# A change to a kernel

A Trainium2 kernel in raw Bass. Each change is traced through the code before it is run; then its result is given, and at the end why.

## The inputs

From the reference program:

~~~python
kernel_name = 'mk_metaformer_d2_conv_nchw128_r4_c515b0'
~~~

The reference program's inputs, by name, type and shape:

~~~text
x: float32 [4, 32, 28, 28]
L0_conv_w_shift1: float32 [32, 32, 1, 1]
L0_conv_w_add1: float32 [32, 32, 1, 1]
L0_conv_bn1_gamma: float32 [32]
L0_conv_bn1_beta: float32 [32]
L0_conv_bn1_mean: float32 [32]
L0_conv_bn1_var: float32 [32]
L0_conv_w_shift2: float32 [32, 32, 3, 3]
L0_conv_w_add2: float32 [32, 32, 3, 3]
L0_conv_bn2_gamma: float32 [32]
L0_conv_bn2_beta: float32 [32]
L0_conv_bn2_mean: float32 [32]
L0_conv_bn2_var: float32 [32]
L0_ffn_ffn_w1: float32 [33, 19, 32, 128]
L0_ffn_ffn_b1: float32 [33, 19, 128]
L0_ffn_ffn_w2: float32 [33, 19, 128, 32]
L0_ffn_ffn_b2: float32 [33, 19, 32]
L0_ffn_wq: float32 [33, 19, 32, 32]
L0_ffn_wk: float32 [33, 19, 32, 32]
L0_ffn_wv: float32 [33, 19, 32, 32]
L0_ffn_wo: float32 [33, 19, 32, 32]
L0_ffn_attn_mask: bool [33, 19]
L0_ffn_ffn_mask: bool [33, 19]
L1_conv_w1: float32 [32, 32, 3, 3]
L1_conv_b1: float32 [32]
L1_conv_w2: float32 [32, 32, 3, 3]
L1_conv_b2: float32 [32]
L1_conv_s_in: float32 [1]
L1_conv_s_a1: float32 [1]
L1_conv_s_a2: float32 [1]
L1_ffn_sigma: float32 [16]
L1_ffn_phi: float32 [1024, 16]
L1_ffn_M_u: float32 [4, 3, 32, 32]
L1_ffn_M_phi_plus: float32 [4, 16, 32, 32]
L1_ffn_M_phi_minus: float32 [4, 16, 32, 32]
L1_ffn_log_weights: float32 [4]
L1_ffn_gumbel: float32 [4]
~~~

## The kernel

This version passes the check below. Parts that the changes do not touch are left out, as marked.

~~~python
from contextlib import ExitStack, contextmanager
import concourse.bass as bass
from concourse import mybir
F32 = mybir.dt.float32
BF16 = mybir.dt.bfloat16
I32 = mybir.dt.int32
U32 = mybir.dt.uint32
U8 = mybir.dt.uint8
ALU = mybir.AluOpType
ACT = mybir.ActivationFunctionType
AX = mybir.AxisListType
ds = bass.ds
P = 128
NIMG, C, SIDE = 4, 32, 28
T = SIDE * SIDE
QU = T // 4
HT = T // 2
# ... lines 18 to 20 left out
NB, NOPS, HID = 33, 19, 128
STEPS = (3, 4, 3)
WARM = dict(inputs=4, means=1, deviations=4, choice=8, weights=8, exponentials=5, sums=2)
OPW = 1024
# ... lines 25 to 30 stand in the diff
SEGS = [(0, 49, 3), (49, 98, 2), (98, 196, 1), (196, 392, 0)]
PC = dict(g=0, be=2, mu=4, va=6, cb=8, sc=10, lw=13, gu=17, sg=21, n=25)
_c, CC = 0, {}
for _n, _w in (("bones", 128), ("vsel", 32), ("spread", 512), ("eps5", 1), ("eps6", 1), ("head", 0), ("ident", 128), ("nident", 128), ("sel1", 256), ("sel2", 256), ("corr", 128),
               ("perm", 128), ("zero", 128), ("ones", 128), ("dsel", 128), ("dmask", 1),
# ... lines 36 to 61 left out
def build(nc, x, par, con, ws1, wa1c, wa1r, ws2, wa2c, wa2r, amt, fmt, fwa, fwb, aw,
          cw1, cw2, phe, pho, mpp, mpm, mu, out):
    with ExitStack() as ctx:
        def sb(name, shape, dt=F32):
            return ctx.enter_context(nc.sbuf_tensor(name, shape, dt))
        def sem(name):
            return ctx.enter_context(nc.semaphore(name))
        PS = ctx.enter_context(nc.psum_tensor("PS", [P, 8, 512], F32))
        X = sb("X", [P, T]); XN = sb("XN", [P, T])
        TMP = sb("TMP", [P, NIMG * PS_ * PS_])
        XC, SQ, SD, RS = (TMP[:, n * T:n * T + T] for n in range(4))
        SDC = sb("SDC", [P, QU]); RSC = sb("RSC", [P, QU]); Y1 = sb("Y1", [P, T])
        H1P = sb("H1P", [P, PADF]); S2P = sb("S2P", [P, PADF])
        Y2R = TMP[:, :].rearrange("p (b t) -> p b t", b=NIMG)
        X1 = sb("X1", [P, T]); HSUM = sb("H", [P, PS_ * SIDE]); H = HSUM[:, 0:T]
        pool_ = sb("pool_", [P, 2 * NQ * T + NK * (NPH + 1)])
# ... lines 78 to 84 stand in the diff
        QZ = sb("QZ", [P, 4, T])
        Y1R = QZ
        PAR = sb("PAR", [P, PC["n"]]); CON = sb("CON", [P, CC["n"]])
        WS1 = sb("WS1", [P, P]); DMK = sb("DMK", [P, 1]); CORRN = sb("CORRN", [P, C])
        WA1 = sb("WA1", [P, CQ]); WA1R = sb("WA1R", [P, C])
        WS2 = sb("WS2", [P, 9, P]); WA2 = sb("WA2", [P, 9 * CQ]); WA2R = sb("WA2R", [P, 9 * C])
        BN = sb("BN", [P, 24])
        AMT = sb("AMT", [P, NOPS * NB], U8); FMT = sb("FMT", [P, NOPS * NB], U8)
        AMF = HSUM[:, 0:NOPS * NB]; KEYT = sb("KEYT", [P, NOPS * NB])
        LOOK = sb("LOOK", [P, NOPS * NB]); NEXT = sb("NEXT", [P, NOPS]); CAND = sb("CAND", [P, NOPS]); MX8 = sb("MX8", [P, 8])
        KMAX = sb("KMAX", [P, 1]); PREV = sb("PREV", [P, 1])
# ... lines 96 to 107 stand in the diff
        WS1N = CQ2[:, 0:2 * C].bitcast(F32)
        WS2N = CQ1[:, 0:9 * 2 * C].bitcast(F32).rearrange("p (k m) -> p k m", k=9)
        NMG = sb("NMG", [P, 1])
        WMX = sb("WMX", [P, 2]); WRW = sb("WRW", [P, 2]); QS = sb("QS", [P, 24])
        MPP = sb("MPP", [P, 4, P]); MPM = sb("MPM", [P, 4, P]); MSC = sb("MSC", [P, 4, P])
        ASEG = sb("ASEG", [P, 2, 4, P]); MUR = sb("MUR", [P, 4, 96]); MUS = sb("MUS", [P, 4, 96])
        MUB = sb("MUB", [P, 12, P]); WSM = sb("WSM", [P, 48]); WIX = sb("WIX", [P, 8], U32)
        UPZ = CW1[:, 0:2 + 1024]
        URV = CW2[:, 0:1024]
        def con_(name, w=None, rows=P):
            a = CC[name]
            return CON[0:rows, a:a + (w or P)]
        def par_(name, i=0, w=1):
            return PAR[:, PC[name] + i:PC[name] + i + w]
        def half(ap, h):
            return ap[:, h * HT:(h + 1) * HT]
        def quarter(ap, q):
            return ap[:, q * QU:(q + 1) * QU]
        def rows(ap, h, dh=0, dw=0):
            v = ap[:, 0:PS_ * PS_].rearrange("p (a b) -> p a b", a=PS_)
# ... lines 128 to 135 stand in the diff
        def inner(b0, h, n=2):
            v = Y2R.rearrange("p b (r c) -> p b r c", r=PS_)
            return v[:, b0:b0 + n, 1 + h * HROWS:1 + h * HROWS + HROWS, 1:1 + SIDE]
        def grid(ap):
            return ap.rearrange("p (a b) -> p a b", b=SIDE)
        SEL = {True: con_("sel1", 256).rearrange("p (c m) -> p c m", c=CQ),
               False: con_("sel2", 256).rearrange("p (c m) -> p c m", c=CQ)}
        def by_image(src, n, c0=0, w=None):
            return [(slice(32 * b, 32 * b + 32), bass.AP(src.tensor, c0 + 8 * n * b, [[32 * n, 4], [n, 8], [1, w or n]])) for b in range(NIMG)]
        s = {n: sem(n) for n in (
            "sp_woke idle_src corr_in ws_rep x_low_in x_in par_in con_in wa1_in w_a_in sum_in mask_in ws2_in cw_in strip_in mst_in "
            "ln_mean ln_cent ln_sq ln_var ln_sd ln_rs ln_bc ln_out con_head "
# ... lines 148 to 155 stand in the diff
        ctx.enter_context(nc.allow_non_contiguous_dma("weights' rows are short"))
        block = ctx.enter_context(nc.Block())
        @block.sync
        def _(sp):
            sp.dma_start(half(X, 0), half(x, 0)).then_inc(s["x_in"], 16)
# ... lines 161 to 186 left out
            sp.wait_ge(s["adder_done"], 2)
# ... lines 188 to 195 left out
            with active_steps(sp, code) as c:
# ... lines 197 to 199 left out
                with sp.If((c & 1) > 0):
                    sp.dma_start(W4R[:, :, :].rearrange("p i m -> p (i m)"),
                                 aw[ds(w, 1), :, :].broadcast_to([NIMG, C, 4 * C])).then_inc(s["att_w"], 16)
                    sp.nop()
                with sp.If((c & 2) > 0):
                    sp.dma_start(W1R[:, :],
                                 fwa[ds(w, 1), :, :].broadcast_to([NIMG, C, HID + 1])).then_inc(s["ffn_wa"], 16)
                    sp.dma_start(W2S[:, :], fwb[ds(w, 1), :, :].rearrange("a h d -> (a h) d")).then_inc(s["ffn_wb"], 16)
# ... lines 208 to 215 left out
            sp.dma_start(out, Y1[:, :]).then_inc(s["stored"], 16)
            sp.wait_ge(s["stored"], 16)
        @block.gpsimd
        def _(g):
            hd = CC["head"]
            g.dma_start(CON[:, 0:hd], con[:, 0:hd]).then_inc(s["con_head"], 16)
            g.dma_start(CON[:, hd:], con[:, hd:]).then_inc(s["con_in"], 16)
# ... lines 223 to 225 left out
            g.tensor_copy(WS1[:, :].rearrange("p (n m) -> p n m", n=4),
                          WS1N.unsqueeze(1).to_broadcast([P, 4, C])).then_inc(s["ws_rep"], 1)
            g.wait_ge(s["con_in"], 16)
            g.tensor_copy(CORRN[0:C, :].rearrange("p (a c) -> p a c", a=4),
                          con_("corr").rearrange("p (a b c) -> p a b c", a=4, b=NIMG)[0:C, :, 0, :]).then_inc(s["corr_in"], 1)
            g.wait_ge(s["ws2_in"], 256)
# ... lines 232 to 246 stand in the diff
            g.memset(UPZ, 0.0).then_inc(s["zeroed"], 1)
            g.memset(URV, 0.0).then_inc(s["zeroed"], 1)
        @block.scalar
        def _(a):
            def norm(k, eps):
                for h in range(2):
                    a.wait_ge(s["ln_cent"], 2 * k + h + 1)
                    a.activation(half(SQ, h), half(XC, h), ACT.Square).then_inc(s["ln_sq"], 1)
                a.wait_ge(s["ln_var"], k + 1)
                a.activation(SDC[:, :], bank(2, QU), ACT.Sqrt, bias=con_(eps, 1)).then_inc(s["ln_sd"], 1)
            a.dma_start(half(X, 1), half(x, 1)).then_inc(s["x_low_in"], 16)
            a.wait_ge(s["par_in"], 80)
            a.wait_ge(s["con_head"], 16)
            a.activation(BN[:, 0:2], par_("va", 0, 2), ACT.Sqrt, bias=con_("eps5", 1)).then_inc(s["bn_sd"], 1)
            a.activation(WSM[:, 36:40], par_("sg", 0, 4), ACT.Sqrt).then_inc(s["sg_ready"], 1)
            a.wait_ge(s["sg_ready"], 1)
            a.activation(WSM[:, 40:44], WSM[:, 36:40], ACT.Sqrt).then_inc(s["sg_ready"], 1)
            norm(0, "eps6")
            for h in range(2):
                a.wait_ge(s["c1_done"], h + 1)
                a.activation(Y1R[:, 0:2, h * HT:h * HT + HT], PS[:, 4 - 4 * h:6 - 4 * h, 0:HT], ACT.Copy).then_inc(s["y1_ready"], 1)
            a.wait_ge(s["y1_ready"], 4)
            a.wait_ge(s["wa1_in"], 32)
            for g in range(CQ):
                if ON_ACT[g]:
                    if g >= RG:
                        a.wait_ge(s["ring_free"], g - RG + 1)
                    a.activation(RING[:, g % RG, :, :], Y1R[:, :, :], ACT.Abs, bias=WA1[:, g:g + 1],
                                 scale=-1.0).then_inc(s["act_unit"], 1)
            a.wait_ge(s["adder_done"], 1)
            a.wait_ge(s["bn_ready"], 1)
            a.wait_ge(s["pads"], 1)
            for h in range(2):
                a.activation(rows(H1P, h, 1, 1), grid(bank(6 + h)), ACT.Relu, bias=BN[:, 10:11],
                             scale=BN[:, 8:9]).then_inc(s["h1_ready"], 1)
            a.wait_ge(s["w_chain"], 2)
            a.activation(WSM[:, 8:12], WSM[:, 4:8], ACT.Exp, accum_out=WSM[:, 12:13]).then_inc(s["wexp"], 1)
            a.activation(WSM[:, 44:45], con_("eps6", 1), ACT.Sqrt)
            a.wait_ge(s["pads"], 6)
            a.wait_ge(s["c2_done"], 1)
            for c in range(2):
                a.activation(inner(0, 0, 4)[64 * c:64 * c + 64], PS[0:64, 0:4, 0:HT].rearrange("p b (r c) -> p b r c", r=HROWS),
                             ACT.Copy).then_inc(s["y2_ready"], 1)
            a.wait_ge(s["y2_ready"], 4)
            a.wait_ge(s["w_a_in"], 64)
            for n in range(9 * CQ):
                g = CQ + n
                if n == CQ:
                    for h in range(2):
                        a.wait_ge(s["s2_done"], h + 1)
# ... lines 297 to 303 stand in the diff
                if n in (63, 66):
                    i = (n - 63) // 3
                    a.wait_ge(s["cq_chain"], 2 * i + 2)
                    a.activation((CQ1, CQ2)[i][:, :], (CW1, CW2)[i][:, :], ACT.Identity, bias=NMG[:, 0:1]).then_inc(s["cq_done"], 1)
                if ON_ACT[g]:
                    a.wait_ge(s["ring_free"], g - RG + 1)
                    a.activation(RING[:, g % RG, :, :].rearrange("p b (r c) -> p b r c", r=SIDE), window(n // CQ), ACT.Abs,
                                 bias=WA2[:, n:n + 1], scale=-1.0).then_inc(s["act_unit"], 1)
            a.wait_ge(s["adder_done"], 2)
            for h in range(2):
                a.activation(half(SQ, h), bank(6 + h), ACT.Relu, bias=BN[:, 11:12], scale=BN[:, 9:10]).then_inc(s["h2_ready"], 1)
# ... lines 315 to 319 left out
            a.reg_mov(na, 0); a.reg_mov(nf, 0)
            chosen = a.alloc_register("a_chosen")
            a.reg_mov(chosen, 1)
            with active_steps(a, code) as c:
# ... lines 324 to 364 stand in the diff
                    a.activation(WSM[:, 44:45], con_("eps6", 1), ACT.Relu)
                    a.wait_ge(s["ffn_wa"], k * 16 + 16)
                    a.wait_ge(s["ffn_wb"], k * 16 + 16)
                    for u in range(0, 8, 2):
                        a.wait_ge(s["ffn_h1"], k * 8 + (u + 1))
                        a.activation(HIDT[:, u, :], bank(u), ACT.Relu, bias=B1S).then_inc(s["hid_act"], 1)
                    a.wait_ge(s["ffn_out"], k * 2 + 1)
                    a.activation(half(H, 0), bank(0), ACT.Identity, bias=B2S).then_inc(s["ffn_h"], 1)
# ... lines 373 to 378 left out
            a.activation(WSM[:, 44:45], con_("eps6", 1), ACT.Sqrt)
            norm(2, "eps6")
            for i in range(2):
                for h in range(2):
                    a.wait_ge(s["cc_done"], 2 * i + h + 1)
# ... lines 384 to 390 stand in the diff
                a.activation(URV[:, 1024 - lo - HT:1024 - lo], UPZ[:, 2 + lo + HT - 1:2 + lo - 1:-1],
                             ACT.Copy).then_inc(s["urv_ready"], 1)
            a.wait_ge(s["ut_done"], 1)
            a.activation(UT[:, 0:4, :], PS[:, 4, 0:512].rearrange("p (i m) -> p i m", i=4), ACT.Copy).then_inc(s["ut_ready"], 1)
            for u in range(0, 64, 2):
# ... lines 396 to 398 left out
                a.activation(UEV[:, u % 8, :], bank(u % 6), ACT.Copy).then_inc(s["uev_act"], 1)
        @block.vector
        def _(v):
# ... lines 402 to 408 left out
            def batch_norms():
                v.wait_ge(s["sum_in"], 16 * 12)
                v.tensor_reduce(BN[:, 2:3], WA1R[:, :], AX.X, ALU.add)
                bl(v.tensor_reduce(BN[:, 3:4], WA2R[:, :], AX.X, ALU.add))
                v.wait_ge(s["bn_sd"], 1)
                bl(v.reciprocal(BN[:, 4:6], BN[:, 0:2]))
# ... lines 415 to 419 left out
                v.tensor_tensor(BN[:, 10:12], BN[:, 14:16], par_("be", 0, 2), ALU.add).then_inc(s["bn_ready"], 1)
            def norm(k, src, dst, dst_free=None):
                for h in range(2):
                    v.wait_ge(s["ln_mean"], 2 * k + h + 1)
                    v.tensor_tensor(half(XC, h), half(src, h), bank(h), ALU.subtract).then_inc(s["ln_cent"], 1)
                v.wait_ge(s["ln_sd"], k + 1)
                v.reciprocal(RSC[:, :], SDC[:, :]).then_inc(s["ln_rs"], 1)
                for h in range(2):
                    v.wait_ge(s["ln_bc"], 2 * k + h + 1)
                    v.tensor_tensor(dst(h), half(XC, h), bank(h), ALU.mult).then_inc(s["ln_out"], 1)
# ... lines 430 to 435 left out
            v.memset(XC[:, 0:QU], 0.0).then_inc(s["idle_src"], 1)
            v.wait_ge(s["par_in"], 80)
            wl(v.tensor_tensor(WSM[:, 0:4], par_("lw", 0, 4), par_("gu", 0, 4), ALU.add))
            v.tensor_reduce(WSM[:, 13:14], WSM[:, 0:4], AX.X, ALU.max).then_inc(s["bn_chain"], 1)
# ... lines 440 to 442 left out
            v.memset(WSM[:, 16:24], -1.0).then_inc(s["bn_chain"], 1)
# ... lines 444 to 447 left out
            for h in range(2):
                v.wait_ge(s["c1_done"], h + 1)
                v.tensor_copy(Y1R[:, 2:4, h * HT:h * HT + HT], PS[:, 6 - 4 * h:8 - 4 * h, 0:HT]).then_inc(s["y1_ready"], 1)
# ... lines 451 to 463 left out
            def look_ahead():
                v.tensor_tensor(lk, b4, PREV[0:1, :].unsqueeze(2).to_broadcast([1, NOPS, NB]), ALU.is_lt)
                v.drain()
                v.tensor_tensor(lk, lk, kt, ALU.mult)
                v.drain()
                v.tensor_reduce(NEXT[0:1, :], lk, AX.X, ALU.max)
                v.drain()
                v.tensor_tensor(NEXT[0:1, :], NEXT[0:1, :], con_("opw", NOPS, 1), ALU.add)
                v.drain()
            def past():
                v.tensor_single_scalar(PINT[0:1, :], KINT[0:1, :], OPW - 4, ALU.bitwise_and)
                v.drain()
                v.tensor_copy(PREV[0:1, :], PINT[0:1, :])
                v.drain()
# ... lines 478 to 486 left out
            v.tensor_tensor(WSM[:, 24:28], WSM[:, 32:36], WSM[:, 16:20], ALU.add).then_inc(s["w_soft"], 1)
# ... lines 488 to 493 left out
            def widest():
                v.wait_ge(s["wmx_rows"], 1)
                v.tensor_reduce(WRW[0:1, :], PS[0:1, 0, 0:256].rearrange("p (a b) -> p a b", a=2), AX.X, ALU.max).then_inc(s["wmx_row"], 1)
            def scales():
                v.wait_ge(s["wmx_bc"], 1)
                ql(v.tensor_scalar(QS[:, 0:2], PS[:, 1, 0:2], 1.0 / 127.0, None, ALU.mult))
                v.reciprocal(QS[:, 2:4], QS[:, 0:2]).then_inc(s["q_sc"], 1)
# ... lines 501 to 507 left out
            def box(step):
                if step == 0:
                    v.wait_ge(s["s2_ready"], 2)
                    v.tensor_tensor(hs, y2[:, :, 0:SIDE], y2[:, :, 1:1 + SIDE], ALU.add).then_inc(s["xs9_chain"], 1)
                else:
                    v.wait_ge(s["xs9_chain"], step)
                if step == 1:
                    v.tensor_tensor(hs, hs, y2[:, :, 2:2 + SIDE], ALU.add).then_inc(s["xs9_chain"], 1)
                if step == 2:
                    v.tensor_tensor(xs, hs[:, 0:SIDE, :], hs[:, 1:1 + SIDE, :], ALU.add).then_inc(s["xs9_chain"], 1)
                if step == 3:
                    v.tensor_tensor(xs, xs, hs[:, 2:2 + SIDE, :], ALU.add).then_inc(s["xs9_ready"], 1)
# ... lines 520 to 540 left out
            def u_mixers(i):
                v.wait_ge(s["u_mixed"], i)
                if i == 0:
                    v.tensor_scalar(MUS[:, 0, :], MUR[:, 0, :], WSM[:, 24:25], None, ALU.mult).then_inc(s["u_mixed"], 1)
                else:
                    v.scalar_tensor_tensor(MUS[:, i, :], MUR[:, i, :], WSM[:, 24 + i:25 + i], MUS[:, i - 1, :],
                                           ALU.mult, ALU.add).then_inc(s["u_mixed"], 1)
            def quantised(i, step):
                src = (CW1, CW2)[i]
                if step == 0:
                    v.wait_ge(s["q_sc"], 1)
                    v.tensor_scalar(src[:, :], src[:, :], QS[:, 2 + i:3 + i], -128.0, ALU.mult, ALU.max).then_inc(s["cq_chain"], 1)
                if step == 1:
                    v.wait_ge(s["cq_chain"], 2 * i + 1)
                    v.tensor_scalar(src[:, :], src[:, :], 127.0, MAGIC, ALU.min, ALU.add).then_inc(s["cq_chain"], 1)
# ... lines 556 to 574 left out
            v.tensor_reduce(WMX[:, 0:1], CW1[:, :], AX.X, ALU.max, apply_absolute_value=True).then_inc(s["wmx_part"], 1)
            v.tensor_reduce(WMX[:, 1:2], CW2[:, :], AX.X, ALU.max, apply_absolute_value=True).then_inc(s["wmx_part"], 1)
            v.wait_ge(s["pads"], 6)
            v.wait_ge(s["c2_done"], 1)
            for c in range(2):
                v.tensor_copy(inner(0, 1, 4)[64 * c:64 * c + 64],
                              PS[64:128, 0:4, 0:HT].rearrange("p b (r c) -> p b r c", r=HROWS)).then_inc(s["y2_ready"], 1)
# ... lines 582 to 613 left out
            v.tensor_tensor(kt, kt, af, ALU.add).then_inc(s["key_ready"], 1)
# ... lines 615 to 617 left out
            for h in range(2):
                v.wait_ge(s["h2_ready"], h + 1)
                v.tensor_tensor(half(XC, h), half(SQ, h), half(XN, h), ALU.add).then_inc(s["x1_tmp"], 1)
                v.wait_ge(s["x1_tmp"], h + 1)
                v.scalar_tensor_tensor(half(X1, h), half(XC, h), 0.0, half(X, h), ALU.max, ALU.add).then_inc(s["x1_ready"], 1)
            v.wait_ge(s["x1_ready"], 2)
            norm(1, X1, lambda h: half(H, h))
            def decide(count):
                v.wait_ge(s["row_done"], count)
                row = PS[0:1, 6, 0:NOPS]
                v.tensor_reduce(KMAX[0:1, :], row, AX.X, ALU.max)
                v.drain()
                v.scalar_tensor_tensor(CAND[0:1, :], row, KMAX[0:1, :], NEXT[0:1, :], ALU.is_equal, ALU.mult)
                v.drain()
                v.tensor_reduce(KMAX[0:1, :], CAND[0:1, :], AX.X, ALU.max)
                v.drain()
                v.tensor_copy(KINT[0:1, :], KMAX[0:1, :]).then_inc(s["decided"], 1)
                v.drain()
            def residual():
                v.tensor_tensor(X[:, :], X1[:, :], H[:, :], ALU.add).then_inc(s["x2_ready"], 1)
# ... lines 638 to 644 left out
            v.reg_mov(chosen, 1)
            v.reg_mov(na, 0); v.reg_mov(nf, 0)
            with active_steps(v, code) as c:
                past()
# ... lines 649 to 698 stand in the diff
                    v.wait_ge(s["ffn_wa"], k * 16 + 16)
                    v.wait_ge(s["ffn_wb"], k * 16 + 16)
                    for u in range(1, 8, 2):
                        v.wait_ge(s["ffn_h1"], k * 8 + (u + 1))
                        v.tensor_scalar(HIDT[:, u, :], bank(u), B1S, 0.0, ALU.add, ALU.max).then_inc(s["hid_dve"], 1)
                    v.wait_ge(s["ffn_out"], k * 2 + 2)
                    v.tensor_scalar(half(H, 1), bank(1), B2S, None, ALU.add).then_inc(s["ffn_h"], 1)
# ... lines 706 to 712 left out
            norm(2, X, lambda h: half(XN, h))
            def hold(src, recip, low, high, tmp):
                ql(v.tensor_scalar(tmp, src, recip, low, ALU.mult, ALU.max))
                ql(v.tensor_scalar(tmp, tmp, high, MAGIC, ALU.min, ALU.add))
            v.wait_ge(s["pads"], 7)
            for h in range(2):
                v.wait_ge(s["ln_out"], 4 + h + 1)
                hold(half(XN, h), QS[:, 4:5], -128.0, 127.0, half(SD, h))
                v.tensor_scalar(rows(XQP, h, 1, 1), grid(half(SD, h)), -MAGIC, None, ALU.add).then_inc(s["q_xin"], 1)
            for h in range(2):
                v.wait_ge(s["cv_relu"], h + 1)
                hold(half(SQ, h), QS[:, 5:6], 0.0, 255.0, half(XC, h))
                v.tensor_scalar(rows(HQP, h, 1, 1), grid(half(XC, h)), -MAGIC, None, ALU.add).then_inc(s["cv_q"], 1)
            for h in range(2):
                v.wait_ge(s["cv_relu"], 2 + h + 1)
                hold(half(SQ, h), QS[:, 6:7], 0.0, 255.0, half(SD, h))
# ... lines 729 to 735 stand in the diff
            for u in range(1, 64, 2):
                v.wait_ge(s["u_done"], u + 1)
                if u >= 8:
                    v.wait_ge(s["mix_done"], u // 4 - 1)
                v.tensor_copy(UEV[:, u % 8, :], bank(u % 6)).then_inc(s["uev_dve"], 1)
            v.wait_ge(s["mix_done"], 16)
            x3 = X1[:, :].rearrange("p (t a) -> p t a", a=2)
            y = Y1[:, :].rearrange("p (t a) -> p t a", a=2)
            for a2 in range(2):
                v.tensor_tensor(y[:, :, a2], x3[:, :, a2], bank(6 + a2), ALU.add).then_inc(s["y_ready"], 1)
        @block.tensor
        def _(t):
            def mm(out_, lhsT, rhs, start=True, stop=True):
                return t.matmul(out_, lhsT, rhs, start=start, stop=stop, skip_group_check=True)
            def keep_warm(n, src=CON, b=3):
                for _ in range(n):
                    mm(bank(b, QU), src[:, 0:P], src[:, 0:QU])
            def spread(h, to):
                for q in (2 * h, 2 * h + 1):
                    last = mm(PS[:, to + h, QU * (q % 2):QU * (q % 2) + QU], con_("spread", 512)[:, P * q:P * q + P], RSC[:, :])
                return last
            def norm(k, src, ready=None):
                for h in range(2):
# ... lines 759 to 762 left out
                    mm(bank(h), con_("bones"), half(src, h)).then_inc(s["ln_mean"], 1)
                keep_warm(WARM["means"])
                for q in range(4):
                    t.wait_ge(s["ln_sq"], 2 * k + q // 2 + 1)
                    last = mm(PS[32 * q:32 * q + 32, 2, 0:QU], con_("vsel", C), quarter(SQ, q))
                last.then_inc(s["ln_var"], 1)
                keep_warm(WARM["deviations"])
                t.wait_ge(s["ln_rs"], k + 1)
                for h in range(2):
                    spread(h, 0).then_inc(s["ln_bc"], 1)
            t.wait_ge(s["idle_src"], 1)
            keep_warm(WARM["inputs"], XC)
            t.wait_ge(s["con_head"], 16)
            norm(0, X)
# ... lines 777 to 798 left out
            mm(PS[0:1, 5, 500:501], CON[:, 0:1], CON[:, 0:1]).then_inc(s["adder_done"], 1)
# ... lines 800 to 815 left out
            for n in range(9 * CQ):
                if n == 8:
                    t.wait_ge(s["wmx_part"], 2)
                    for i in range(2):
                        last = mm(PS[0:1, 0, 128 * i:128 * i + 128], WMX[:, i:i + 1], con_("ident"))
                    last.then_inc(s["wmx_rows"], 1)
                if n == 26:
                    t.wait_ge(s["wmx_row"], 1)
                    mm(PS[:, 1, 0:2], con_("ones", P, 1), WRW[0:1, :]).then_inc(s["wmx_bc"], 1)
                group(CQ + n)
            t.wait_ge(s["xs9_ready"], 1)
            for h in range(2):
                last = mm(bank(6 + h), con_("ident"), half(XS9, h), False, False)
            last.then_inc(s["adder_done"], 1)
            norm(1, X1, "x1_ready")
            t.wait_ge(s["ln_out"], 4)
            def token_row():
                mm(PS[0:1, 6, 0:32], H[:, 0:1], con_("ident", 32)).then_inc(s["row_done"], 1)
                keep_warm(WARM["choice"])
# ... lines 835 to 840 left out
            chosen = t.alloc_register("t_chosen")
            t.reg_mov(chosen, 1)
            with active_steps(t, code) as c:
# ... lines 844 to 940 stand in the diff
                    k = t.snap(nf, min_val=0, max_val=NB)
                    t.wait_ge(s["ffn_wa"], k * 16 + 16)
                    for h in range(2):
                        for b in range(NIMG):
                            q = slice(32 * b, 32 * b + 32)
                            mm(bank(4 * h + b), W1R[q, 0:HID], half(H, h)[q]).then_inc(s["ffn_h1"], 1)
                    for h in range(2):
                        t.wait_ge(s["hid_act"], k * 4 + 2 * h + 2)
                        t.wait_ge(s["hid_dve"], k * 4 + 2 * h + 2)
                        if h == 0:
                            t.wait_ge(s["ffn_wb"], k * 16 + 16)
                        for b in range(NIMG):
                            last = mm(PS[32 * b:32 * b + 32, h, 0:HT], W2S[:, 0:C], HIDT[:, 4 * h + b, :])
                        last.then_inc(s["ffn_out"], 1)
                    t.wait_ge(s["ffn_h"], k * 2 + 2)
# ... lines 956 to 1118 left out
~~~

## The check

Each version is built for the chip and then run in the instruction-level simulator with its race detector on. The run must end, and the outputs must be finite and agree with the reference within bounds. A version can fail by a data race, a semaphore race, a deadlock, NaN or inf, wrong values, a read of memory that it has not written, or a refusal by the build. The simulator fills memory that was never written with NaN and refuses most reads of bytes that still belong to an earlier tile. The race detector takes semaphore waits and drains, with what follows from them, as order. Queue order serves between TensorE's matmuls and transposes, except in the row-tile case below; on another engine it does not order a compute instruction's write after an earlier compute instruction's read, whatever the distance. It also counts as data races, when nothing orders them, two engines on one PSUM bank and 32-partition quadrant, reads included; two matmuls from different row tiles of one tiling mode into one bank and quadrant; and two Pool instructions in which different Q7 cores both read or both write the same 16 partitions, the cores being counted from each operand's start partition. A wait on an engine's compute instruction covers its earlier compute instructions. Most reads of SBUF or PSUM bytes last written under another tensor's name are refused, padding included.

## Change 1, to the kernel above

~~~diff
--- before.py
+++ after.py
@@ -25,6 +25,8 @@
 QT, NQ = 112, 7
 NK = 16
 NPH = T // 2
+QC, Q0 = (4 * QT, 3 * QT), (0, 4 * QT)
+PR = 3
 LE, LO = NPH + 127, NPH + 128
 MAGIC = 12582912.0
 SCALE = float(C) ** -0.5
@@ -78,7 +80,6 @@
         RING = pool_[:, 0:RG * NIMG * T].rearrange("p (n b t) -> p n b t", n=RG, b=NIMG)
         arena = pool_[:, 0:2 * NQ * T]
         HO = pool_[:, 2 * NQ * T:].rearrange("p (k t) -> p k t", k=NK)
-        SCR = arena[:, :].rearrange("p (n t) -> p n t", n=2 * NQ)
         HIDT = arena[:, 0:4 * T].rearrange("p (n t) -> p n t", n=8)
         UEV = arena[:, 0:4 * T].rearrange("p (n t) -> p n t", n=8)
         HE = sb("HE", [P, NK, NPH])
@@ -96,12 +97,16 @@
         KINT = sb("KINT", [P, 1], I32); PINT = sb("PINT", [P, 1], I32)
         W1R = sb("W1R", [P, HID + 1]); W2S = sb("W2S", [P, C + 1])
         B1S = W2S[:, C:C + 1]; B2S = W1R[:, HID:HID + 1]
-        W4R = sb("W4R", [P, 4, C]); W4B = sb("W4B", [P, 4, P])
-        VT = sb("VT", [P, NQ, P]); SMX = sb("SMX", [P, NQ])
+        W4R = sb("W4R", [P, 4, C])
+        VT = sb("VT", [P, NIMG, NQ * C])
+        TOPS = sb("TOPS", [P, 2 * NQ, NIMG]); REST = sb("REST", [P, NQ, NIMG])
+        MB = sb("MB", [P, NQ, P], BF16); MROW = sb("MROW", [P, T], BF16)
+        IDB = sb("IDB", [P, QT], BF16); MINUS = sb("MINUS", [P, QT], BF16)
         XS9 = Y1
         UT = WS2[:, 0:8, :]
-        KEYS = Y1; TOP = SD
-        AE = [X, XN, XC, SQ]
+        KEYS = Y1; QT_ = QZ[:, 0, :]
+        NUM = RS; DEN = SD
+        PT = arena[:, 0:PR * NIMG * QC[0]].rearrange("p (n b t) -> p n b t", n=PR, b=NIMG)
         CW1 = sb("CW1", [P, 9 * P]); CW2 = sb("CW2", [P, 9 * P])
         CQ1 = sb("CQ1", [P, 9 * P], BF16); CQ2 = sb("CQ2", [P, 9 * P], BF16)
         XQP = H1P[:, 0:PADF // 2].bitcast(BF16); HQP = H1P[:, PADF // 2:PADF].bitcast(BF16)
@@ -128,8 +133,6 @@
             return v[:, h * HROWS + dh:h * HROWS + dh + HROWS, dw:dw + SIDE]
         def bank(b, w=HT, rows_=slice(0, P)):
             return PS[rows_, b, 0:w]
-        def score_banks(b, j):
-            return 0 if b and j == 0 else 2 * ((j + 1) % 2)
         def window(tap):
             v = Y2R.rearrange("p b (r c) -> p b r c", r=PS_)
             return v[:, :, tap // 3:tap // 3 + SIDE, tap % 3:tap % 3 + SIDE]
@@ -148,8 +151,8 @@
             "bn_sd bn_ready bn_chain pads zeroed c1_done y1_ready ring_free dve_unit act_unit adder_done "
             "h1_ready c2_done y2_ready s2_done s2_ready xs9_ready xs9_chain h2_ready x1_tmp x1_ready "
             "key_chain key_ready row_done decided "
-            "ffn_wa ffn_wb att_w ffn_h1 hid_act hid_dve ffn_out ffn_h att_diag wo_diag att_proj keys_done qz_act qz_dve v_proj v_done "
-            "st_done score_cp top_step top_tr smax_done mrow_done less_max exp_done pv_done ae_done att_den att_rs att_bc att_wo att_num att_h "
+            "ffn_wa ffn_wb att_w ffn_h1 hid_act hid_dve ffn_out ffn_h att_proj keys_done q_done v_proj v_done "
+            "sc_done st_done top_step top_split top_rows row_act row_dve exp_done pv_done num_out den_out att_scaled att_wo att_h "
             "wmx_part wmx_rows wmx_row wmx_bc q_sc q_chain cq_chain cq_done x2_ready q_xin cc_done cv_relu cv_q x3_ready "
             "wexp w_soft u_mixed w_chain sg_ready d_chain d_ready ar_done ut_done ut_ready urv_ready u_done uev_act uev_dve mix_done y_ready stored"
         ).split()}
@@ -232,15 +235,14 @@
             for tap in range(9):
                 g.tensor_copy(WS2[:, tap, :].rearrange("p (n m) -> p n m", n=4),
                               WS2N[:, tap, :].unsqueeze(1).to_broadcast([P, 4, C])).then_inc(s["ws_rep"], 1)
-            g.memset(W4B[:, :, :], 0.0).then_inc(s["zeroed"], 1)
+            g.memset(MB[:, :, :], 0.0).then_inc(s["zeroed"], 1)
+            g.memset(MINUS[:, :], -1.0).then_inc(s["zeroed"], 1)
+            g.tensor_copy(IDB[:, :], con_("ident", QT)).then_inc(s["zeroed"], 1)
             g.memset(MUB[:, :, :], 0.0).then_inc(s["zeroed"], 1)
             g.wait_ge(s["ln_out"], 2)
             edge = Y2R.rearrange("p b (r c) -> p b r c", r=PS_)
             for e in (edge[:, :, 0, :], edge[:, :, PS_ - 1, :], edge[:, :, 1:1 + SIDE, 0], edge[:, :, 1:1 + SIDE, PS_ - 1]):
                 g.memset(e, 0.0).then_inc(s["pads"], 1)
-            g.wait_ge(s["adder_done"], 1)
-            g.memset(QZ[:, :, :], 0.0).then_inc(s["zeroed"], 1)
-            g.wait_ge(s["zeroed"], 3)
             g.wait_ge(s["adder_done"], 2)
             g.memset(H1P[:, :], 0.0).then_inc(s["pads"], 1)
             g.wait_ge(s["cq_done"], 2)
@@ -297,7 +299,7 @@
                         a.activation(rows(S2P, h, 1, 1), grid(bank(4 + h)), ACT.Copy).then_inc(s["s2_ready"], 1)
                 if n in (52, 55):
                     a.wait_ge(s["u_mixed"], 4)
-                    a.wait_ge(s["zeroed"], 2)
+                    a.wait_ge(s["zeroed"], 4)
                     for b in ((n - 52) // 3 * 2, (n - 52) // 3 * 2 + 1):
                         q = slice(32 * b, 32 * b + 32)
                         a.activation(MUB[q, :, q], MUS[q, :, :].rearrange("p i (l e) -> p (i l) e", e=C), ACT.Copy).then_inc(s["d_ready"], 1)
@@ -324,41 +326,29 @@
                 with a.If((c & 1) > 0):
                     k = a.snap(na, min_val=0, max_val=NB)
                     a.wait_ge(s["att_proj"], k * 4 + 2)
-                    for b in range(2):
-                        q = slice(32 * b, 32 * b + 32)
-                        a.activation(QZ[q, b, :].rearrange("p (h t) -> p h t", h=2), PS[q, 4:6, 0:HT],
-                                     ACT.Copy).then_inc(s["qz_act"], 1)
-                    def exponential(b, j):
-                        a.wait_ge(s["less_max"], k * 28 + (NQ * b + j + 1))
-                        tile = SCR[0:QT, NQ * (b % 2) + j, :]
-                        a.activation(tile, tile, ACT.Exp, scale=SCALE).then_inc(s["exp_done"], 1)
-                    def sums_out(b):
-                        a.wait_ge(s["pv_done"], k * 16 + (4 * b + 4))
-                        a.activation(AE[b][:, :].rearrange("p (h t) -> p h t", h=2), PS[:, 6:8, 0:HT],
-                                     ACT.Copy).then_inc(s["ae_done"], 1)
-                    for b in range(NIMG + 1):
-                        for j in range(NQ):
-                            if b < NIMG:
-                                u = NQ * b + j
-                                a.wait_ge(s["st_done"], k * 28 + (u + 1))
-                                if b >= 2:
-                                    a.wait_ge(s["pv_done"], k * 16 + (4 * (b - 2) + j // 2 + 1))
-                                pr = score_banks(b, j)
-                                a.activation(SCR[0:QT, NQ * (b % 2) + j, :].rearrange("p (h t) -> p h t", h=2),
-                                             PS[0:QT, pr:pr + 2, 0:HT], ACT.Copy).then_inc(s["score_cp"], 1)
-                            if b >= 2 and j == 0:
-                                exponential(b - 2, NQ - 1)
-                            if b >= 2 and j == 1:
-                                sums_out(b - 2)
-                            if b >= 1 and j >= 2:
-                                exponential(b - 1, j - 2)
-                        if b >= 1:
-                            exponential(b - 1, NQ - 2)
-                    exponential(NIMG - 1, NQ - 1)
-                    sums_out(NIMG - 1)
-                    for h in range(2):
-                        a.wait_ge(s["att_wo"], k * 2 + (h + 1))
-                        a.activation(half(RS, h), bank(h), ACT.Copy).then_inc(s["att_num"], 1)
+                    a.activation(QT_[:, :].rearrange("p (h t) -> p h t", h=2), PS[:, 0:2, 0:HT], ACT.Copy).then_inc(s["q_done"], 1)
+                    a.wait_ge(s["v_proj"], k + 1)
+                    a.activation(VT[0:QT, :, :], PS[0:QT, 4:8, 0:C * NQ], ACT.Copy).then_inc(s["v_done"], 1)
+                    a.activation(WSM[:, 44:45], con_("eps6", 1), ACT.Exp)
+                    a.wait_ge(s["top_rows"], k * 2 + 1)
+                    a.activation(MROW[:, 0:QC[0]], bank(6, QC[0]), ACT.Copy).then_inc(s["row_act"], 1)
+                    def sums_out(c):
+                        a.wait_ge(s["pv_done"], k * 14 + (NQ * c + NQ))
+                        a.activation(NUM[:, Q0[c]:Q0[c] + QC[c]], bank(6, QC[c]), ACT.Copy).then_inc(s["num_out"], 1)
+                    for st in range(2 * NQ):
+                        c = st // NQ
+                        for pair in range(2):
+                            u = 2 * st + pair
+                            a.wait_ge(s["st_done"], k * 28 + (u + 1))
+                            if st >= PR:
+                                a.wait_ge(s["pv_done"], k * 14 + (st - PR + 1))
+                            a.activation(PT[0:QT, st % PR, 2 * pair:2 * pair + 2, 0:QC[c]],
+                                         PS[0:QT, 2 * (u % 3):2 * (u % 3) + 2, 0:QC[c]], ACT.Exp, scale=SCALE).then_inc(s["exp_done"], 1)
+                        if st == NQ:
+                            sums_out(0)
+                    sums_out(1)
+                    a.wait_ge(s["att_wo"], k * 2 + 1)
+                    a.activation(H[:, 0:QC[0]], bank(0, QC[0]), ACT.Copy).then_inc(s["att_h"], 1)
                     a.reg_add(na, na, 1)
                 with a.If((c & 2) > 0):
                     k = a.snap(nf, min_val=0, max_val=NB)
@@ -384,7 +374,7 @@
                     a.activation(half(SQ, h), bank(4 + h), ACT.Relu, bias=QS[:, 10 + i:11 + i],
                                  scale=QS[:, 8 + i:9 + i]).then_inc(s["cv_relu"], 1)
             norm(3, "eps5")
-            a.wait_ge(s["zeroed"], 5)
+            a.wait_ge(s["zeroed"], 6)
             for h in range(2):
                 a.wait_ge(s["ln_out"], 6 + h + 1)
                 lo = h * HT
@@ -649,50 +639,36 @@
                 look_ahead()
                 with v.If((c & 1) > 0):
                     k = v.snap(na, min_val=0, max_val=NB)
-                    v.wait_ge(s["att_w"], k * 16 + 16)
-                    for b in range(NIMG):
-                        q = slice(32 * b, 32 * b + 32)
-                        v.tensor_copy(W4B[q, 0:3, q], W4R[q, 0:3, :]).then_inc(s["att_diag"], 1)
-                    v.tensor_copy(W4B[0:64, 3, 0:C], W4R[0:64, 3, :]).then_inc(s["wo_diag"], 1)
                     v.wait_ge(s["att_proj"], k * 4 + 4)
                     v.tensor_copy(KEYS[:, :].rearrange("p (h t) -> p h t", h=2), PS[:, 2:4, 0:HT]).then_inc(s["keys_done"], 1)
-                    for b in range(2, NIMG):
-                        q = slice(32 * b, 32 * b + 32)
-                        v.tensor_copy(QZ[q, b, :].rearrange("p (h t) -> p h t", h=2), PS[q, 4:6, 0:HT]).then_inc(s["qz_dve"], 1)
-                    v.wait_ge(s["v_proj"], k + 1)
-                    v.tensor_copy(VT[0:QT, 0:4, :], PS[0:QT, 6, 0:512].rearrange("p (j m) -> p j m", j=4))
-                    v.tensor_copy(VT[0:QT, 4:7, :], PS[0:QT, 7, 0:384].rearrange("p (j m) -> p j m", j=3)).then_inc(s["v_done"], 1)
-                    def less_max(b, j):
-                        v.wait_ge(s["mrow_done"], k * 4 + (b + 1))
-                        tile = SCR[0:QT, NQ * (b % 2) + j, :].rearrange("p (h t) -> p h t", h=2)
-                        v.tensor_tensor(tile, tile, PS[0:QT, 4:6, 0:HT], ALU.add).then_inc(s["less_max"], 1)
-                    for b in range(NIMG):
-                        for j in range(1, NQ):
-                            v.wait_ge(s["score_cp"], k * 28 + (NQ * b + j + 1))
-                            if j == 1:
-                                if b:
-                                    v.wait_ge(s["top_tr"], k * 4 + b)
-                                before = SCR[0:QT, NQ * (b % 2), :]
-                            else:
-                                v.wait_ge(s["top_step"], k * 24 + (6 * b + j - 1))
-                                before = TOP[0:QT, :]
-                            v.tensor_tensor(TOP[0:QT, :], before, SCR[0:QT, NQ * (b % 2) + j, :], ALU.max).then_inc(s["top_step"], 1)
-                            if b:
-                                less_max(b - 1, j - 1)
-                        v.wait_ge(s["top_tr"], k * 4 + (b + 1))
-                        v.tensor_reduce(SMX[0:QT, 0:4], PS[0:QT, 2, 0:4 * QT].rearrange("p (j m) -> p j m", j=4), AX.X, ALU.max)
-                        v.tensor_reduce(SMX[0:QT, 4:NQ], PS[0:QT, 3, 0:3 * QT].rearrange("p (j m) -> p j m", j=3), AX.X,
-                                        ALU.max).then_inc(s["smax_done"], 1)
-                        if b:
-                            less_max(b - 1, NQ - 1)
-                    for j in range(NQ):
-                        less_max(NIMG - 1, j)
-                    v.wait_ge(s["att_den"], k + 1)
-                    v.reciprocal(RSC[:, :], bank(4, QU)).then_inc(s["att_rs"], 1)
-                    for h in range(2):
-                        v.wait_ge(s["att_num"], k * 2 + (h + 1))
-                        v.wait_ge(s["att_bc"], k * 2 + (h + 1))
-                        v.tensor_tensor(half(H, h), half(RS, h), bank(2 + h), ALU.mult).then_inc(s["att_h"], 1)
+                    for u in range(2 * NQ):
+                        v.wait_ge(s["sc_done"], k * 14 + (u + 1))
+                        v.tensor_reduce(TOPS[0:QT, u, :], PS[0:QT, 4 * (u % 2):4 * (u % 2) + 4, 0:HT], AX.X, ALU.max).then_inc(s["top_step"], 1)
+                    v.drain()
+                    two = TOPS[0:QT, :, :].rearrange("p (j h) b -> p j h b", h=2)
+                    part = [MB[0:QT, :, :].rearrange("p j (b r) -> p j b r", b=NIMG)[:, :, :, r] for r in range(3)]
+                    v.tensor_tensor(REST[0:QT, :, :], two[:, :, 0, :], two[:, :, 1, :], ALU.max)
+                    v.drain()
+                    for r in range(2):
+                        v.tensor_copy(part[r], REST[0:QT, :, :])
+                        v.drain()
+                        v.tensor_tensor(REST[0:QT, :, :], REST[0:QT, :, :], part[r], ALU.subtract)
+                        v.drain()
+                    v.tensor_copy(part[2], REST[0:QT, :, :]).then_inc(s["top_split"], 1)
+                    v.wait_ge(s["top_rows"], k * 2 + 2)
+                    v.tensor_copy(MROW[:, QC[0]:T], bank(7, QC[1])).then_inc(s["row_dve"], 1)
+                    v.wait_ge(s["pv_done"], k * 14 + NQ)
+                    v.tensor_copy(DEN[:, 0:QC[0]], bank(7, QC[0])).then_inc(s["den_out"], 1)
+                    v.drain()
+                    v.reciprocal(DEN[:, 0:QC[0]], DEN[:, 0:QC[0]])
+                    v.drain()
+                    v.wait_ge(s["num_out"], k * 2 + 1)
+                    v.tensor_tensor(NUM[:, 0:QC[0]], NUM[:, 0:QC[0]], DEN[:, 0:QC[0]], ALU.mult).then_inc(s["att_scaled"], 1)
+                    v.wait_ge(s["pv_done"], k * 14 + 2 * NQ)
+                    v.reciprocal(DEN[:, QC[0]:T], bank(7, QC[1]))
+                    v.drain()
+                    v.wait_ge(s["att_wo"], k * 2 + 2)
+                    v.tensor_tensor(H[:, QC[0]:T], DEN[:, QC[0]:T], bank(1, QC[1]), ALU.mult).then_inc(s["att_h"], 1)
                     v.reg_add(na, na, 1)
                 with v.If((c & 2) > 0):
                     k = v.snap(nf, min_val=0, max_val=NB)
@@ -729,7 +705,7 @@
                 ql(v.tensor_scalar(half(RS, h), half(SD, h), -MAGIC, None, ALU.add))
                 v.scalar_tensor_tensor(half(X1, h), half(RS, h), par_("sc", 2), half(X, h), ALU.mult, ALU.add).then_inc(s["x3_ready"], 1)
             v.wait_ge(s["x3_ready"], 2)
-            v.wait_ge(s["zeroed"], 5)
+            v.wait_ge(s["zeroed"], 6)
             norm(3, X1, lambda h: UPZ[:, 2 + h * HT:2 + (h + 1) * HT])
             v.wait_ge(s["ut_done"], 2)
             v.tensor_copy(UT[:, 4:8, :], PS[:, 5, 0:512].rearrange("p (i m) -> p i m", i=4)).then_inc(s["ut_ready"], 1)
@@ -844,97 +820,83 @@
                 keep_warm(WARM["weights"])
                 with t.If((c & 1) > 0):
                     k = t.snap(na, min_val=0, max_val=NB)
-                    t.wait_ge(s["zeroed"], 3)
-                    t.wait_ge(s["att_diag"], k * 4 + 4)
-                    for i, b0 in ((0, 4), (1, 2)):
+                    t.wait_ge(s["zeroed"], 4)
+                    t.wait_ge(s["att_w"], k * 16 + 16)
+                    for i in range(2):
                         for h in range(2):
-                            mm(bank(b0 + h), W4B[:, i, :], half(H, h)).then_inc(s["att_proj"], 1)
+                            for b in range(NIMG):
+                                q = slice(32 * b, 32 * b + 32)
+                                last = mm(bank(2 * i + h, HT, q), W4R[q, i, :], half(H, h)[q])
+                            last.then_inc(s["att_proj"], 1)
                     for j in range(NQ):
-                        last = mm(PS[0:QT, 6 + j // 4, P * (j % 4):P * (j % 4) + P], H[:, QT * j:QT * j + QT], W4B[:, 2, :])
+                        for b in range(NIMG):
+                            q = slice(32 * b, 32 * b + 32)
+                            last = mm(PS[0:QT, 4 + b, C * j:C * j + C], H[q, QT * j:QT * j + QT], W4R[q, 2, :])
                     last.then_inc(s["v_proj"], 1)
+                    t.wait_ge(s["q_done"], k + 1)
                     t.wait_ge(s["keys_done"], k + 1)
-                    def scores(b, j):
-                        u, pr = NQ * b + j, score_banks(b, j)
-                        if j == 0:
-                            t.wait_ge(s["qz_act" if b < 2 else "qz_dve"], k * 2 + (b % 2 + 1))
-                        if b and j < 2:
-                            t.wait_ge(s["score_cp"], k * 28 + (u if j else u - 1))
-                        elif j > 2 or (b == 0 and j == 2):
-                            t.wait_ge(s["score_cp"], k * 28 + (u - 1))
-                        for h in range(2):
-                            last = mm(PS[0:QT, pr + h, 0:HT], KEYS[:, QT * j:QT * j + QT], half(QZ[:, b, :], h))
-                        last.then_inc(s["st_done"], 1)
-                    def maxima_transposed(b):
-                        t.wait_ge(s["top_step"], k * 24 + (6 * b + 6))
-                        for j in range(NQ):
-                            last = mm(PS[0:QT, 2 + j // 4, QT * (j % 4):QT * (j % 4) + QT], TOP[0:QT, QT * j:QT * j + QT],
-                                      con_("ident", QT, QT))
-                        last.then_inc(s["top_tr"], 1)
-                    def maxima_spread(b):
-                        t.wait_ge(s["smax_done"], k * 4 + (b + 1))
-                        if b:
-                            t.wait_ge(s["less_max"], k * 28 + NQ * b)
-                        else:
-                            t.wait_ge(s["qz_act"], k * 2 + 2)
-                            t.wait_ge(s["qz_dve"], k * 2 + 2)
-                        for lo in (0, 112, 224, 336, 392, 448, 560, 672):
-                            j, h = lo // QT, lo // HT
-                            n = min(QT * (j + 1), HT if lo < HT else T) - lo
-                            last = mm(PS[0:QT, 4 + h, lo - HT * h:lo - HT * h + n], SMX[0:QT, j:j + 1].to_broadcast([QT, QT]),
-                                      con_("nident", QT, QT)[:, lo - QT * j:lo - QT * j + n])
-                        last.then_inc(s["mrow_done"], 1)
-                    def weigh(b, pair):
-                        t.wait_ge(s["exp_done"], k * 28 + (NQ * b + min(2 * pair + 2, NQ)))
-                        if pair == 0:
-                            if b:
-                                t.wait_ge(s["ae_done"], k * 4 + b)
-                            else:
-                                t.wait_ge(s["v_done"], k + 1)
-                        for h in range(2):
-                            for w in range(2):
-                                for e in range(2):
-                                    j = 2 * pair + e
-                                    if j < NQ:
-                                        q = 64 * w + 32 * e
-                                        last = mm(PS[q:q + 32, 6 + h, 0:HT],
-                                                  con_("ones", C, QT) if w else VT[0:QT, j, 32 * b:32 * b + 32],
-                                                  half(SCR[0:QT, NQ * (b % 2) + j, :], h), pair == 0, j + 2 >= NQ)
+                    for u in range(2 * NQ):
+                        j, h = u // 2, u % 2
+                        if u == 1:
+                            t.wait_ge(s["v_done"], k + 1)
+                        if u >= 2:
+                            t.wait_ge(s["top_step"], k * 14 + (u - 1))
+                        for b in range(NIMG):
+                            q = slice(32 * b, 32 * b + 32)
+                            last = mm(PS[0:QT, 4 * h + b, 0:HT], QT_[q, QT * j:QT * j + QT], half(KEYS, h)[q])
+                        last.then_inc(s["sc_done"], 1)
+                    keep_warm(WARM["exponentials"], b=0)
+                    t.wait_ge(s["top_split"], k + 1)
+                    for j in range(NQ):
+                        last = mm(PS[:, 6 + j // 4, QT * (j % 4):QT * (j % 4) + QT], MB[0:QT, j, :], IDB[0:QT, :])
+                        if j in (3, 6):
+                            last.then_inc(s["top_rows"], 1)
+                    def scores(st):
+                        c, i = st // NQ, st % NQ
+                        for b in range(NIMG):
+                            u = 2 * st + b // 2
+                            if u >= 3 and b % 2 == 0:
+                                t.wait_ge(s["exp_done"], k * 28 + (u - 2))
+                            q = slice(32 * b, 32 * b + 32)
+                            mm(PS[0:QT, 2 * (u % 3) + b % 2, 0:QC[c]], KEYS[q, QT * i:QT * i + QT], QT_[q, Q0[c]:Q0[c] + QC[c]], True, False)
+                        if st == 0:
+                            t.wait_ge(s["row_act"], k + 1)
+                        if st == NQ:
+                            t.wait_ge(s["row_dve"], k + 1)
+                        for b in range(NIMG):
+                            u = 2 * st + b // 2
+                            q = slice(32 * b, 32 * b + 32)
+                            last = mm(PS[0:QT, 2 * (u % 3) + b % 2, 0:QC[c]], MINUS[q, :], MROW[q, Q0[c]:Q0[c] + QC[c]], False, True)
+                            if b % 2:
+                                last.then_inc(s["st_done"], 1)
+                    def weigh(st):
+                        c, i = st // NQ, st % NQ
+                        if st == 0:
+                            t.wait_ge(s["row_dve"], k + 1)
+                        if st == NQ:
+                            t.wait_ge(s["num_out"], k * 2 + 1)
+                            t.wait_ge(s["den_out"], k + 1)
+                        t.wait_ge(s["exp_done"], k * 28 + (2 * st + 2))
+                        for w in range(2):
+                            for b in range(NIMG):
+                                last = mm(bank(6 + w, QC[c], slice(32 * b, 32 * b + 32)),
+                                          con_("ones", C, QT) if w else VT[0:QT, b, C * i:C * i + C],
+                                          PT[0:QT, st % PR, b, 0:QC[c]], i == 0, i == NQ - 1)
                         last.then_inc(s["pv_done"], 1)
-                    for b in range(NIMG):
-                        for j in range(NQ):
-                            scores(b, j)
-                            if b >= 1 and j == 0:
-                                if b >= 2:
-                                    weigh(b - 2, 2)
-                                maxima_transposed(b - 1)
-                            if b >= 1 and j == 1:
-                                if b >= 2:
-                                    weigh(b - 2, 3)
-                                maxima_spread(b - 1)
-                            if b >= 1 and j in (5, 6):
-                                weigh(b - 1, j - 5)
-                    maxima_transposed(NIMG - 1)
-                    weigh(NIMG - 2, 2)
-                    maxima_spread(NIMG - 1)
-                    weigh(NIMG - 2, 3)
-                    keep_warm(WARM["exponentials"], b=0)
-                    for pair in range(4):
-                        weigh(NIMG - 1, pair)
-                    t.wait_ge(s["wo_diag"], k + 1)
-                    keep_warm(WARM["sums"], b=0)
-                    t.wait_ge(s["ae_done"], k * 4 + 4)
-                    for b in range(NIMG):
-                        for q in range(4):
-                            last = mm(PS[32 * q:32 * q + 32, 4, 0:QU], con_("dsel")[:, 32 * b:32 * b + 32], quarter(AE[b], q),
-                                      b == 0, b == 3)
-                    last.then_inc(s["att_den"], 1)
-                    for h in range(2):
+                    for st in range(2 * NQ):
+                        scores(st)
+                        if st:
+                            weigh(st - 1)
+                    weigh(2 * NQ - 1)
+                    t.wait_ge(s["att_scaled"], k + 1)
+                    for c in range(2):
+                        if c:
+                            t.wait_ge(s["num_out"], k * 2 + 2)
                         for b in range(NIMG):
-                            last = mm(PS[32 * b:32 * b + 32, h, 0:HT], W4B[:, 3, 0:C], half(AE[b], h))
+                            q = slice(32 * b, 32 * b + 32)
+                            last = mm(bank(c, QC[c], q), W4R[q, 3, :], NUM[q, Q0[c]:Q0[c] + QC[c]])
                         last.then_inc(s["att_wo"], 1)
-                    t.wait_ge(s["att_rs"], k + 1)
-                    for h in range(2):
-                        spread(h, 2).then_inc(s["att_bc"], 1)
+                    keep_warm(WARM["sums"])
                     t.wait_ge(s["att_h"], k * 2 + 2)
                     t.reg_add(na, na, 1)
                 with t.If((c & 2) > 0):
~~~

### Trace

1. Hunks in order.
- Constants QC=(448,336), Q0=(0,448) and PR=3 appear. SCR is dropped.
- W4B, SMX, TOP and AE are dropped. VT becomes [P,4,224]. TOPS, REST, MB, MROW, IDB and MINUS are added. QT_ aliases QZ[:,0,:], NUM aliases RS, DEN aliases SD, and PT is a view of arena.
- score_banks is dropped and the semaphore names are replaced.
- Pool: memsets of MB and MINUS, a copy into IDB, and the QZ memset with its waits removed. The `zeroed` thresholds become 4 and 6.
- ACT: Q copy from banks 0-1, V copy from banks 4-7, a dummy Exp, MROW first part from bank 6, exponentials from rotating bank pairs, sums out, and H first part.
- DVE: keys copy from banks 2-3, maxima by 14 reduces over banks 0-3 or 4-7, a three-part bf16 split, MROW second part, reciprocals, and H second part.
- PE: row-tiled projections, a score pass for maxima, warm matmuls into bank 0, row spreading, a second score pass, weighing, and the output projection.

2. Do the `zeroed` counts agree? The order on Pool is MB 1, MINUS 2, IDB 3, MUB 4, UPZ 5, URV 6. ACT's MUB wait is 4, PE's attention wait is 4, and the UPZ/URV waits are 6. IDB reads `con_("ident", QT)` after `g.wait_ge(s["con_in"], 16)`. The removed `adder_done` 1 wait guarded the QZ memset, which went with it. All agree.

3. Space: gone are W4B (2048 bytes) and SMX (28). New are TOPS 224, REST 112, MB 1792, MROW 1568, IDB 224 and MINUS 224, which is 4144. VT stays at 3584 bytes. Growth is about 2 KiB; the total cannot be formed from the printed lines. PT needs 3*4*448 = 5376 elements of arena's 2*7*784 = 10976.

4. Do the row-tiled projections collide? `bank(2 * i + h, HT, q)` with `W4R[q, i, :]` puts row tile b into quadrant b only, so no two row tiles share a bank and quadrant. V writes `PS[0:QT, 4 + b, ...]`, so row tile b has bank 4+b to itself. Width is 32*7 = 224 fp32, inside a bank. att_proj reaches 4: ACT waits for 2 (banks 0-1 written) and DVE for 4 (banks 2-3 written). PE meanwhile writes banks 4-7, which neither reads. ACT then waits for v_proj before reading 4-7. This part holds.

5. The maxima pass: `for u in range(2 * NQ)`, j=u//2, h=u%2, output banks 4h to 4h+3.
- u=0: q_done and keys_done have been met, so banks 0-3 are free.
- u=1: `t.wait_ge(s["v_done"], k + 1)` frees banks 4-7.
- u=2: waits top_step 1, the reduce of u=0, so banks 0-3 are free.
- u=7: waits top_step 6, the reduce of u=5, so banks 4-7 are free.
- u=12: waits top_step 11, the reduce of u=10; it writes banks 0-3.
- u=13: waits top_step 12, the reduce of u=11; it writes banks 4-7.
The DVE reduce takes [112,4,392] to TOPS[0:112,u,0:4]; shapes match and one PSUM input is used. Inside the loop every reuse is ordered.

6. What does PE touch straight after the loop? The next lines are `keep_warm(WARM["exponentials"], b=0)` and only then `t.wait_ge(s["top_split"], k + 1)`. WARM gives exponentials=5, and keep_warm issues `mm(bank(b, QU), ...)`, so five matmuls write bank 0, columns 0:196, all four quadrants. Bank 0 was last filled by u=12, and its reader is DVE's reduce of u=12, `PS[0:QT, 0:4, 0:HT]`, which increments top_step to k*14+13.

7. Does anything order that reduce before the warm matmuls? PE's last DVE wait is top_step k*14+12, met by the reduce of u=11. A wait on that covers only DVE instructions up to u=11. The reduce of u=12 comes after it on DVE and needs only sc_done 13. The value 13 of top_step is awaited nowhere on PE, and top_split stands behind the warm matmuls. ACT offers no route either: PE's last ACT wait in this stretch is v_done. So a PE write to bank 0 and a DVE read of bank 0, same quadrants, are unordered.

8. Could the timing hide it? The detector takes semaphore order, not time, and the pair has none. In time it is also near: the reduce of u=12 starts about when the reduce of u=11 ends, which is exactly what releases PE to u=13 and then to bank 0. The Trainium skill's PSUM page says a TensorE write and a VectorE read on one bank and quadrant at once raise a collision, and the columns 0:196 are even the same bytes. Garbage in the maximum of block 6, image 0 would mostly only shift the exponent, so values are a lesser concern.

9. The rest, briefly. Row spreading writes banks 6-7 after top_split, which follows all reduces. In the second score pass, u=3 reuses bank 0 with row tile 64 after exp_done 1; st=1's u=2 uses banks 4-5, free after top_split. PT reuse waits pv_done st-2, for st=3 the weigh of step 0. Weigh 0 waits row_dve, and st=0's MINUS product waits row_act, so banks 6-7 are read first. Weigh 7 waits num_out and den_out.

10. Output projection: c=0 writes bank 0 after exp_done 28 and att_scaled; c=1 waits num_out 2. DVE drains between its dependent steps, so DEN and NUM are ordered. MB's unwritten columns are zeroed and the K=32 MINUS product sums three parts with zeros. bf16 operands are paired with bf16. No build refusal is seen.

11. Does the attention branch run? It hangs on `c & 1`, chosen from data through lines left out; a kernel reworked in this branch is most likely exercised. No hang is found, since every threshold is reachable.

12. Weighing: one fault stands, the warm matmuls into bank 0 ahead of any wait for the reduce of u=12. It is met on every attention step, whatever the schedule. The forecast is a data race on PSUM bank 0 between TensorE's write and VectorE's read.

Verdict before the run: it fails with a data race (chance of passing: 4 in 100).

### Result

The version deadlocked.

~~~text
DeadlockException: Deadlock detected!
simulate(): machine quiescent with 6 timeline(s) still parked — deadlock:
  The program has branches, so an instruction said to be still to come may never run.
  Core 0: DVE is stuck at I-1268 (TensorScalarPtr, kernel.py:679): ffn_h1 (Sem153) is 0 and must be >= 2. Nothing found on this core adds to it.
  Core 0: PE is stuck at I-3081 (RegisterAlu, just before kernel.py:923): decided (Sem149) is 1 and must be >= 2. DVE I-1301 (TensorCopy, kernel.py:624) would add 1, but comes 18 instructions after I-1268, where DVE is stuck.
  Core 0: ACT is stuck at I-647 (RegisterAlu, just before kernel.py:367): decided (Sem149) is 1 and must be >= 2. DVE I-1301 (TensorCopy, kernel.py:624) would add 1, but comes 18 instructions after I-1268, where DVE is stuck.
  Core 0: PL is stuck at I-4610 (EventSemaphore, just after kernel.py:250): barrier_Pool_Activation_PE_DVE_SP_gather (Sem96) is 0 and must be >= 4. SP I-4607 (Drain, just after kernel.py:219) would add 1, but comes 17 instructions after I-195, where SP is stuck; 3 more instructions would add to it.
  Core 0: SP is stuck at I-195 (EventSemaphore, just before kernel.py:216): decided (Sem149) is 1 and must be >= 2. DVE I-1301 (TensorCopy, kernel.py:624) would add 1, but comes 18 instructions after I-1268, where DVE is stuck.
~~~

## Trying a fix

DVE waits in the FFN branch for `ffn_h1` 2 and reads 0, although its waits on `ffn_wa` and `ffn_wb` have passed, so SP also took that branch. PE and ACT stand past it, waiting for `decided` 2. In ACT's attention body the added line `c = st // NQ` rebinds the step code `c` at the same Python scope and leaves 1. PE's added `for c in range(2):` does the same. The following `If((c & 2) > 0)` is then built from the constant 0, so neither engine enters FFN. The helpers' own `c` is local and harmless. A repair needs other names in both loops, so that the tests read the code again. Step 7's unordered read of bank 0 stands too: PE must await `top_step` 13 before warming.

~~~diff
--- before.py
+++ after.py
@@ -337,5 +337,5 @@
                         a.activation(NUM[:, Q0[c]:Q0[c] + QC[c]], bank(6, QC[c]), ACT.Copy).then_inc(s["num_out"], 1)
                     for st in range(2 * NQ):
-                        c = st // NQ
+                        span = st // NQ
                         for pair in range(2):
                             u = 2 * st + pair
@@ -343,6 +343,6 @@
                             if st >= PR:
                                 a.wait_ge(s["pv_done"], k * 14 + (st - PR + 1))
-                            a.activation(PT[0:QT, st % PR, 2 * pair:2 * pair + 2, 0:QC[c]],
-                                         PS[0:QT, 2 * (u % 3):2 * (u % 3) + 2, 0:QC[c]], ACT.Exp, scale=SCALE).then_inc(s["exp_done"], 1)
+                            a.activation(PT[0:QT, st % PR, 2 * pair:2 * pair + 2, 0:QC[span]],
+                                         PS[0:QT, 2 * (u % 3):2 * (u % 3) + 2, 0:QC[span]], ACT.Exp, scale=SCALE).then_inc(s["exp_done"], 1)
                         if st == NQ:
                             sums_out(0)
@@ -846,4 +846,5 @@
                             last = mm(PS[0:QT, 4 * h + b, 0:HT], QT_[q, QT * j:QT * j + QT], half(KEYS, h)[q])
                         last.then_inc(s["sc_done"], 1)
+                    t.wait_ge(s["top_step"], k * 14 + (2 * NQ - 1))
                     keep_warm(WARM["exponentials"], b=0)
                     t.wait_ge(s["top_split"], k + 1)
@@ -890,10 +891,10 @@
                     weigh(2 * NQ - 1)
                     t.wait_ge(s["att_scaled"], k + 1)
-                    for c in range(2):
-                        if c:
+                    for span in range(2):
+                        if span:
                             t.wait_ge(s["num_out"], k * 2 + 2)
                         for b in range(NIMG):
                             q = slice(32 * b, 32 * b + 32)
-                            last = mm(bank(c, QC[c], q), W4R[q, 3, :], NUM[q, Q0[c]:Q0[c] + QC[c]])
+                            last = mm(bank(span, QC[span], q), W4R[q, 3, :], NUM[q, Q0[span]:Q0[span] + QC[span]])
                         last.then_inc(s["att_wo"], 1)
                     keep_warm(WARM["sums"])
~~~

With `c` left alone, PE and ACT test the same code as DVE and SP, and PE raises `ffn_h1`. The added wait asks for 13 of the 14 `top_step` increments, all reachable without PE's later work, and orders the reduce of u=12 before the bank 0 writes. No space changes. The main risk is a race or a value error in later steps or in left-out lines, which the deadlock kept from showing. The printed counts and bank handovers appear sound. Chance of passing: 80 in 100.

The patched version passed the check.

The pass confirms that PE and ACT reach their FFN bodies when `c` keeps the step code; the patched version was not run on a chip. The renames cure the deadlock. The `top_step` wait cures step 7's order fault and gives up the overlap of the warm matmuls with the reduce of u=12, but no run tested it alone. "PE must await `top_step` 13" is too strong: warming after the `top_split` wait would also be ordered.

## Why change 1 failed

The deciding rule is Python's, and it comes from the code: a name bound in an engine's function body holds its last value, and `with a.If(...)` opens no Python scope of its own. The rebinding happens while the program is built, so the FFN test is lost whether or not the attention branch runs. Before the change, the printed attention bodies bound no name `c`, so `c` kept the code.

A chip would hang too (not run): the Trainium skill's page on debugging hangs lists unsatisfiable semaphore waits as a cause.

The second rule is that a wait on a DVE compute instruction covers it and earlier compute ones, not the next reduce. Before the change, the warm matmuls into bank 0 followed `weigh(NIMG - 2, 3)`, and the last scores in banks 0 and 1 had been copied out by ACT before the maxima that PE awaited.

The trace in hindsight. Step 11 went wrong: "No hang is found, since every threshold is reachable." It looked only inside the attention branch and assumed the FFN branch after it was unchanged. Setting `for c in range(2):` beside `with active_steps(t, code) as c:` and the next `with t.If((c & 2) > 0):` would have shown that PE drops its FFN matmuls. Step 1 listed the new ACT and PE work without noting the reused name. Whether attention ran is not settled by the message, and the fault does not need it.

Steps 6 to 8 named a second fault, which stands by the printed waits, though no run reported it. The patched version closes it. Step 12's "one fault stands" was false, and so was its forecast of a data race as the result: that race needs the attention branch to run, while the lost bodies are fixed at build.

To carry over. When a change adds loop variables or other assigned names inside a branch of a Python-built kernel, check each against names bound outside and read again later, here the runtime mask `c`; compare which engines rebind it, since a branch lost on only some engines leaves the others waiting.
